# A change to a kernel

A Trainium2 kernel in Tile. Each change is traced through the code before it is run; then its result is given, and at the end why.

## The inputs

From the reference program:

~~~python
kernel_name = 'mk_seq_preln_d1_jaxref_r4_e4cb5b'
~~~

The reference program's inputs, by name, type and shape:

~~~text
L0_attn_x: float32 [8, 1024, 256]
L0_attn_ln1_g: float32 [256]
L0_attn_ln1_b: float32 [256]
L0_attn_ln2_g: float32 [256]
L0_attn_ln2_b: float32 [256]
L0_attn_Wr: float32 [256, 256]
L0_attn_Ww: float32 [256, 256]
L0_attn_Wk: float32 [256, 256]
L0_attn_Wv: float32 [256, 256]
L0_attn_Wo: float32 [256, 256]
L0_attn_time_decay: float32 [256]
L0_attn_time_first: float32 [256]
L0_attn_Wkey: float32 [1024, 256]
L0_attn_Wval: float32 [256, 1024]
L0_attn_Wrec: float32 [256, 256]
L0_ffn_expert_sel: float32 [32, 256]
L0_ffn_keys: float32 [32, 256, 128]
L0_ffn_values: float32 [32, 128, 256]
~~~

## The kernel

This version passes the check below.

~~~python
from contextlib import ExitStack
import concourse.bass as bass
import concourse.tile as tile
from concourse import mybir
from concourse._compat import with_exitstack
from concourse.masks import make_identity
F32 = mybir.dt.float32
BF16 = mybir.dt.bfloat16
U32 = mybir.dt.uint32
I32 = mybir.dt.int32
AF = mybir.ActivationFunctionType
ALU = mybir.AluOpType
AX = mybir.AxisListType
PSUM = bass.MemoryType.PSUM
DRAM = bass.MemoryType.DRAM
ET = mybir.EngineType
P = 128
EPS = 1e-5
WKV_EPS = 1e-8
TOP = 4
PAD = 4
TAGS = 8
NOWHERE = float(1 << 20)
RUN = 8
TS = 256
GROUPS = ((12, 6, 1.8, 4, 0.8), (4, 4, 1.0, 2, 1.0))
@with_exitstack
def rwkv_then_routed_experts(
    ctx: ExitStack,
    tc: tile.TileContext,
    x: bass.AP,
    cols: bass.AP,
    w_att: bass.AP,
    w_key: bass.AP,
    w_val: bass.AP,
    w_sel: bass.AP,
    w_exp: bass.AP,
    out: bass.AP,
):
    nc = tc.nc
    B, S, D = x.shape
    F = w_key.shape[-1]
    NE = w_exp.shape[1]
    KC = D // P
    FC = F // P
    TB = 512
    NT = TB // P
    NB = S // TB
    SJ = TS // P
    DX = D + TAGS
    EW = KC * P + D
    const = ctx.enter_context(tc.tile_pool(name="const", bufs=1))
    keep = ctx.enter_context(tc.tile_pool(name="keep", bufs=1))
    p1 = ctx.enter_context(tc.tile_pool(name="p1", bufs=1))
    p2 = ctx.enter_context(tc.tile_pool(name="p2", bufs=2))
    p3 = ctx.enter_context(tc.tile_pool(name="p3", bufs=3))
    p4 = ctx.enter_context(tc.tile_pool(name="p4", bufs=4))
    p16 = ctx.enter_context(tc.tile_pool(name="p16", bufs=16))
    ps_a = ctx.enter_context(tc.tile_pool(name="ps_a", bufs=4, space=PSUM))
    ps_c = ctx.enter_context(tc.tile_pool(name="ps_c", bufs=4, space=PSUM))
    dram = ctx.enter_context(tc.tile_pool(name="dram", bufs=1, space=DRAM))
    blocks = [(b, n) for b in range(B) for n in range(NB)]
    groups, first = [], 0
    for size, *_ in GROUPS:
        groups.append(list(range(first, first + size)))
        first += size
    assert first == len(blocks)
    group_of = {i: g for g, members in enumerate(groups) for i in members}
    def load(i):
        b, n = blocks[i]
        xt = p3.tile([P, NT, D], F32, tag="x", name=f"x_{i}")
        nc.sync.dma_start(out=xt, in_=x[b, n * TB : (n + 1) * TB, :].rearrange("(t p) d -> p t d", p=P))
        return xt
    mine = {}
    def fetch_block(i):
        mine[i] = {"x": load(i)}
    fetch_block(0)
    ident = const.tile([P, P], F32, name="ident")
    make_identity(nc, ident)
    nhalf = const.tile([P, 2 * NT], F32, name="nhalf")
    nc.gpsimd.memset(nhalf, -0.5)
    csb = const.tile([P, 5, KC], F32, name="csb")
    nc.scalar.dma_start(out=csb, in_=cols)
    att = const.tile([P, 6, KC, D], F32, name="att")
    for m in (1, 2, 3, 0, 4, 5):
        nc.scalar.dma_start(out=att[:, m], in_=w_att[m].rearrange("(c p) e -> p c e", p=P))
    fetch_block(1)
    wkey = const.tile([P, KC, F], F32, name="wkey")
    nc.sync.dma_start(out=wkey, in_=w_key.rearrange("(c p) f -> p c f", p=P))
    wval = const.tile([P, FC, D], F32, name="wval")
    nc.sync.dma_start(out=wval, in_=w_val.rearrange("(c p) d -> p c d", p=P))
    wsel = const.tile([P, KC, NE], F32, name="wsel")
    nc.scalar.dma_start(out=wsel, in_=w_sel.rearrange("(c p) e -> p c e", p=P))
    wexp = const.tile([P, NE, EW], F32, name="wexp")
    def load_experts(part):
        es = slice(part * NE // 4, (part + 1) * NE // 4)
        tc.keep_in_program_order(nc.sync.dma_start(out=wexp[:, es], in_=w_exp[:, es]))
    W_R, W_W, W_K, W_V, W_O, W_REC = range(6)
    edec = const.tile([P, KC], F32, name="edec")
    nc.scalar.activation(edec, csb[:, 4, :], AF.Exp)
    ones = const.tile([P, P], BF16, name="ones")
    nc.gpsimd.memset(ones, 1.0)
    before = const.tile([P, P], BF16, name="before")
    nc.gpsimd.affine_select(
        before, ones, pattern=[[1, P]], compare_op=ALU.is_gt, fill=0.0, base=0, channel_multiplier=-1
    )
    region1, xs, ys, n_tiles, regions = [], [], [], [], []
    for g, members in enumerate(groups):
        gt = len(members) * TB
        r = const.tile([P, NE], F32, name=f"region1_{g}")
        nc.gpsimd.iota(
            r,
            pattern=[[gt + TS, NE]],
            base=TS + 1,
            channel_multiplier=0,
            allow_small_or_imprecise_dtypes=True,
        )
        region1.append(r)
        n_tiles.append(gt * TOP // TS + NE // 2)
        regions.append(NE * (gt + TS))
        xs.append(dram.tile([regions[g] + TS, DX], F32, name=f"xs_{g}"))
        ys.append(dram.tile([gt * TOP, D], F32, name=f"ys_{g}"))
    tile_no = const.tile([P, 1], F32, name="tile_no")
    nc.gpsimd.iota(
        tile_no, pattern=[[0, 1]], base=0, channel_multiplier=1, allow_small_or_imprecise_dtypes=True
    )
    place = const.tile([P, NT], F32, name="place")
    nc.gpsimd.iota(
        place,
        pattern=[[TOP * P, NT]],
        base=0,
        channel_multiplier=TOP,
        allow_small_or_imprecise_dtypes=True,
    )
    acc_d = [dram.tile([TB, D], F32, name=f"acc_{i}") for i in range(len(blocks))]
    def apart(kind, g, ins):
        key = f"{kind}_{g}"
        tc.declare_no_dep(ins.ins, group=key, reason="the rows are disjoint")
        tc.add_to_no_dep_group(key, ins.ins)
    def clear(g):
        zeros = p2.tile([P, DX], F32, tag="g", name=f"zeros_{g}")
        nc.gpsimd.memset(zeros, 0.0)
        nc.gpsimd.memset(zeros[:, D : D + 1], NOWHERE)
        front_rows = xs[g][: regions[g], :].rearrange("(e r) d -> e r d", e=NE)[:, :TS, :]
        fills = []
        for j in range(SJ):
            fills.append(
                nc.sync.dma_start(
                    out=front_rows[:, j * P : (j + 1) * P, :].rearrange("e p d -> p e d"),
                    in_=zeros[:, None, :].to_broadcast([P, NE, DX]),
                )
            )
            fills.append(
                nc.sync.dma_start(
                    out=xs[g][regions[g] + j * P : regions[g] + (j + 1) * P, :], in_=zeros
                )
            )
        for fill in fills:
            apart("scatter", g, fill)
    def after_first_norm(ins):
        tc.add_manual_dep(
            ins.ins,
            mine[0]["c_made"].ins.name,
            mybir.DependencyInfo(mybir.DependencyClass.NoSync, mybir.DependencyReason.DATA),
            reason="the norm goes first",
        )
    def moments(src, i, k):
        mv = p2.tile([P, NT, 2], F32, tag="mv", name=f"mv_{i}_{k}")
        for t in range(NT):
            st = p3.tile([P, 6], F32, tag="st", name=f"st_{i}_{k}_{t}")
            first = nc.vector.bn_stats(st, src[:, t, :])
            if i == 2 and k == "a" and t == 0:
                after_first_norm(first)
            nc.vector.bn_aggr(mv[:, t, :], st)
        return mv
    def rsqrt(ve, i, k):
        n = ve.shape[-1]
        if i < 2 and k == "ab":
            rs = p2.tile([P, n], F32, tag=f"rs_{k}", name=f"rs_{i}_{k}")
            nc.gpsimd.tensor_tensor(rs, ve, nhalf, ALU.pow)
            return rs
        bits = p2.tile([P, n], I32, tag=f"bits_{n}", name=f"bits_{i}_{k}")
        nc.vector.tensor_scalar(bits, ve.bitcast(I32), 1, None, ALU.logical_shift_right)
        rs = p2.tile([P, n], F32, tag=f"rs_{k}", name=f"rs_{i}_{k}")
        nc.vector.tensor_scalar(rs.bitcast(I32), bits, -1.0, float(0x5F3759DF), ALU.mult, ALU.add)
        step = p2.tile([P, n], F32, tag=f"step_{n}", name=f"step_{i}_{k}")
        for _ in range(3):
            nc.vector.tensor_tensor(step, ve, rs, ALU.mult)
            nc.vector.scalar_tensor_tensor(step, step, -0.5, rs, ALU.mult, ALU.mult)
            nc.vector.scalar_tensor_tensor(rs, step, 1.5, rs, ALU.add, ALU.mult)
        return rs
    def transposed(src, c, i, k):
        ps = ps_a.tile([P, TB], F32, tag="a", name=f"tr_{i}_{k}_{c}")
        for t in range(NT):
            nc.tensor.transpose(ps[:, t * P : (t + 1) * P], src[:, t, c * P : (c + 1) * P], ident)
        return ps
    def project(w, rhs, i, k):
        ps = ps_a.tile([P, TB], F32, tag="a", name=f"pj_{i}_{k}")
        for c in range(KC):
            nc.tensor.matmul(ps, w(c), rhs[:, c, :], start=(c == 0), stop=(c == KC - 1))
        return ps
    counted = {}
    routed = {}
    stores = {g: [] for g in range(len(groups))}
    def norm_a(i):
        m = mine[i]
        x = m["x"]
        mv = moments(x, i, "a")
        ve = p2.tile([P, 2 * NT], F32, tag="ve_ab", name=f"ve_{i}_ab")
        nc.vector.tensor_scalar(ve[:, :NT], mv[:, :, 1], EPS, None, ALU.add)
        nc.vector.tensor_scalar(ve[:, NT:], mv[:, :, 1], 1.0 + EPS, EPS * EPS, ALU.mult, ALU.add)
        rs = rsqrt(ve, i, "ab")
        nb = p2.tile([P, NT], F32, tag="nb_b", name=f"nb_{i}_b")
        nc.vector.scalar_tensor_tensor(nb, mv[:, :, 0], -1.0, rs[:, NT:], ALU.mult, ALU.mult)
        m["b"] = rs[:, NT:], nb
        xa = m["xa"] = p2.tile([P, NT, D], F32, tag="xa", name=f"xa_{i}")
        for t in range(NT):
            nc.vector.tensor_scalar(
                xa[:, t, :], x[:, t, :], mv[:, t, 0:1], rs[:, t : t + 1], ALU.subtract, ALU.mult
            )
    def norm_b(i):
        m = mine[i]
        m["xn1"] = p2.tile([P, NT, D], F32, tag="xn", name=f"xn1_{i}")
        apply(m["x"], m["xn1"], *m["b"])
    def turn_b(i):
        m = mine[i]
        xT = p3.tile([P, KC, TB], F32, tag="xT", name=f"xT1_{i}")
        for c in range(KC):
            ps = transposed(m["xn1"], c, i, "b")
            nc.scalar.activation(
                xT[:, c, :], ps, AF.Identity, bias=csb[:, 1, c : c + 1], scale=csb[:, 0, c : c + 1]
            )
        m["xT1"] = xT
    def mix_wk(i, c):
        m = mine[i]
        if c == 0:
            m["rw"] = p1.tile([P, KC, TB], F32, tag="rw", name=f"rw_{i}")
            m["tail"] = p2.tile([P, 2, KC], F32, tag="tail", name=f"tail_{i}")
        es = slice(c * P, (c + 1) * P)
        ps = project(lambda k: att[:, W_W, k, es], m["xT1"], i, f"w{c}")
        ek = p2.tile([P, TB], F32, tag="ek", name=f"ek_{i}_{c}")
        nc.scalar.activation(ek, ps, AF.Exp)
        ps = project(lambda k: att[:, W_K, k, es], m["xT1"], i, f"k{c}")
        nc.vector.tensor_tensor(ek, ps, ek, ALU.subtract)
        nc.scalar.activation(ek, ek, AF.Exp)
        m["ek", c] = ek
    def mix_vr(i, c):
        m = mine[i]
        es = slice(c * P, (c + 1) * P)
        ps = project(lambda k: att[:, W_V, k, es], m["xT1"], i, f"v{c}")
        ev = p2.tile([P, TB], F32, tag="ev", name=f"ev_{i}_{c}")
        nc.vector.tensor_tensor(ev, ps, m["ek", c], ALU.mult)
        ps = project(lambda k: att[:, W_R, k, es], m["xT1"], i, f"r{c}")
        nc.scalar.activation(m["rw"][:, c, :], ps, AF.Exp, scale=-1.0)
        m["ev", c] = ev
    def mix_scan(i, c):
        n = blocks[i][1]
        m = mine[i]
        ek, ev, rc, tail = m["ek", c], m["ev", c], m["rw"][:, c, :], m["tail"]
        last = mine[i - 1]["tail"] if n else None
        num0 = last[:, 0, c : c + 1] if n else 0.0
        den0 = last[:, 1, c : c + 1] if n else 0.0
        decay = edec[:, c : c + 1].to_broadcast([P, TB])
        nc.vector.tensor_tensor_scan(ek, decay, ek, den0, ALU.mult, ALU.add)
        nc.vector.tensor_tensor_scan(ev, decay, ev, num0, ALU.mult, ALU.add)
        if n + 1 < NB:
            nc.vector.tensor_copy(tail[:, 0, c : c + 1], ev[:, TB - 1 : TB])
            nc.vector.tensor_copy(tail[:, 1, c : c + 1], ek[:, TB - 1 : TB])
        nc.vector.tensor_scalar(rc, rc, 1.0, None, ALU.add)
        nc.vector.scalar_tensor_tensor(rc, ek, WKV_EPS, rc, ALU.add, ALU.mult)
        inverse = nc.vector.reciprocal(rc, rc)
        if i == 1 and c == 0:
            after_first_norm(inverse)
        nc.vector.tensor_tensor(rc, ev, rc, ALU.mult)
    def mix_out(i):
        m = mine[i]
        rw = m["rw"]
        for h in range(NT // 2):
            ps = ps_a.tile([P, 2, D], F32, tag="a", name=f"tm_{i}_{h}")
            for j in range(2):
                t = 2 * h + j
                for c in range(KC):
                    nc.tensor.matmul(
                        ps[:, j, :],
                        rw[:, c, t * P : (t + 1) * P],
                        att[:, W_O, c, :],
                        start=(c == 0),
                        stop=(c == KC - 1),
                    )
            half = m["xa"][:, 2 * h : 2 * h + 2, :]
            nc.vector.tensor_tensor(half, ps, half, ALU.add)
    def scale_shift(src, i, k):
        mv = moments(src, i, k)
        ve = p2.tile([P, NT], F32, tag="ve", name=f"ve_{i}_{k}")
        nc.vector.tensor_scalar(ve, mv[:, :, 1], EPS, None, ALU.add)
        rs = rsqrt(ve, i, k)
        nb = p2.tile([P, NT], F32, tag=f"nb_{k}", name=f"nb_{i}_{k}")
        mine[i][f"{k}_made"] = nc.vector.scalar_tensor_tensor(
            nb, mv[:, :, 0], -1.0, rs, ALU.mult, ALU.mult
        )
        return rs, nb
    def apply(src, dst, rs, nb):
        for t in range(NT):
            tc.keep_in_program_order(
                nc.scalar.activation(
                    dst[:, t, :D], src[:, t, :], AF.Identity, bias=nb[:, t : t + 1], scale=rs[:, t : t + 1]
                )
            )
    def norm_c(i):
        m = mine[i]
        m["c"] = scale_shift(m["xa"], i, "c")
    def add_mix(i):
        m = mine[i]
        nc.vector.tensor_tensor(m["x"], m["x"], m["xa"], ALU.add)
    def apply_c(i):
        m = mine[i]
        m["xn2"] = p2.tile([P, NT, D], F32, tag="xn", name=f"xn2_{i}")
        apply(m["xa"], m["xn2"], *m["c"])
    def turn_c(i):
        m = mine[i]
        xT = p3.tile([P, KC, TB], F32, tag="xT", name=f"xT2_{i}")
        for c in range(KC):
            ps = transposed(m["xn2"], c, i, "c")
            nc.scalar.activation(
                xT[:, c, :], ps, AF.Identity, bias=csb[:, 3, c : c + 1], scale=csb[:, 2, c : c + 1]
            )
        m["xT2"] = xT
    def receptance(i):
        m = mine[i]
        xT = m["xT2"]
        m["sg"] = []
        for h in range(NT // 2):
            ps = ps_a.tile([P, 2, D], F32, tag="a", name=f"rec_{i}_{h}")
            for j in range(2):
                t = 2 * h + j
                for c in range(KC):
                    nc.tensor.matmul(
                        ps[:, j, :],
                        xT[:, c, t * P : (t + 1) * P],
                        att[:, W_REC, c, :],
                        start=(c == 0),
                        stop=(c == KC - 1),
                    )
            sg = p2.tile([P, 2, D], F32, tag="sg", name=f"sg_{i}_{h}")
            nc.scalar.activation(sg, ps, AF.Tanh, scale=0.5)
            m["sg"].append(sg)
        m["cm"] = [ps_c.tile([P, 2, D], F32, tag="c", name=f"cm_{i}_{h}") for h in range(NT // 2)]
    def keys_of(i, f):
        m = mine[i]
        ps = project(lambda k: wkey[:, k, f * P : (f + 1) * P], m["xT2"], i, f"f{f}")
        k2 = p3.tile([P, TB], F32, tag="k2", name=f"k2_{i}_{f}")
        nc.scalar.activation(k2, ps, AF.Relu)
        nc.scalar.activation(k2, k2, AF.Square)
        m["k2", f] = k2
    def values_of(i, f):
        m = mine[i]
        k2 = m.pop(("k2", f))
        for t in range(NT):
            nc.tensor.matmul(
                m["cm"][t // 2][:, t % 2, :],
                k2[:, t * P : (t + 1) * P],
                wval[:, f, :],
                start=(f == 0 and t % 2 == 0),
                stop=(f == FC - 1),
                skip_group_check=True,
            )
    def channel(i, f):
        keys_of(i, f)
        if f:
            values_of(i, f - 1)
    def channel_end(i):
        m = mine[i]
        values_of(i, FC - 1)
        for h in range(NT // 2):
            half = m["x"][:, 2 * h : 2 * h + 2, :]
            sg = m["sg"][h]
            nc.vector.scalar_tensor_tensor(sg, sg, 1.0, m["cm"][h], ALU.add, ALU.mult)
            nc.vector.scalar_tensor_tensor(half, sg, 0.5, half, ALU.mult, ALU.add)
        nc.sync.dma_start(out=acc_d[i].rearrange("(t p) d -> p t d", p=P), in_=m["x"])
    def norm_d(i):
        m = mine[i]
        m["d"] = scale_shift(m["x"], i, "d")
    def apply_d(i):
        m = mine[i]
        m["x3"] = p2.tile([P, NT, DX], F32, tag="x3", name=f"x3_{i}")
        apply(m["x"], m["x3"], *m["d"])
    def turn_d(i):
        m = mine[i]
        xT = p3.tile([P, KC, TB], F32, tag="xT", name=f"xT3_{i}")
        for c in range(KC):
            nc.scalar.copy(xT[:, c, :], transposed(m["x3"], c, i, "d"))
        m["xT3"] = xT
    def gates_of(i):
        m = mine[i]
        xT = m["xT3"]
        ps = ps_a.tile([P, NT, NE], F32, tag="a", name=f"lg_{i}")
        for t in range(NT):
            for c in range(KC):
                nc.tensor.matmul(
                    ps[:, t, :],
                    xT[:, c, t * P : (t + 1) * P],
                    wsel[:, c, :],
                    start=(c == 0),
                    stop=(c == KC - 1),
                )
        el = p1.tile([P, NT, NE], F32, tag="el", name=f"el_{i}")
        nc.scalar.activation(el, ps, AF.Exp, scale=-1.0)
        nc.vector.tensor_scalar(el, el, 1.0, None, ALU.add)
        ga = p2.tile([P, NT, NE + PAD], F32, tag="ga", name=f"ga_{i}")
        nc.vector.memset(ga[:, :, NE:], -1.0)
        nc.vector.reciprocal(ga[:, :, :NE], el)
        m8 = p2.tile([P, NT, 8], F32, tag="m8", name=f"m8_{i}")
        rp = p1.tile([P, NT, NE + PAD], F32, tag="rp", name=f"rp_{i}")
        for t in range(NT):
            nc.vector.max(m8[:, t, :], ga[:, t, :])
        nc.vector.memset(m8[:, :, TOP:], -1.0)
        for t in range(NT):
            nc.vector.match_replace(rp[:, t, :], m8[:, t, :], ga[:, t, :], -2.0)
        chosen = p2.tile([P, NT, NE], BF16, tag="chosen", name=f"chosen_{i}")
        nc.vector.tensor_tensor(chosen, ga[:, :, :NE], rp[:, :, :NE], ALU.not_equal)
        m["ga"], m["chosen"] = ga, chosen
    def rows_of(i):
        m = mine[i]
        g = group_of[i]
        chosen = m["chosen"]
        ps = ps_a.tile([P, NT, NE], F32, tag="a", name=f"rank_{i}")
        prior = counted.get(g)
        nc.tensor.matmul(ps, before, chosen, start=True, stop=False, skip_group_check=True)
        for s in range(1, NT):
            nc.tensor.matmul(
                ps[:, s:, :],
                ones,
                chosen[:, : NT - s, :],
                start=False,
                stop=(s == NT - 1 and prior is None),
                skip_group_check=True,
            )
        total = p2.tile([P, NT, NE], BF16, tag="total", name=f"total_{i}")
        if prior is not None:
            nc.tensor.matmul(ps, ones, prior, start=False, stop=True, skip_group_check=True)
        key = p2.tile([P, NT, NE], F32, tag="key", name=f"key_{i}")
        nc.vector.tensor_tensor(key, ps, region1[g][:, None, :].to_broadcast([P, NT, NE]), ALU.add)
        nc.vector.tensor_tensor(key, key, chosen, ALU.mult)
        k8 = p2.tile([P, NT, 8], F32, tag="k8", name=f"k8_{i}")
        for t in range(NT):
            nc.vector.max(k8[:, t, :], key[:, t, :])
        tc.keep_in_program_order(
            nc.vector.tensor_scalar(
                m["x3"][:, :, D], place, float(groups[g].index(i) * TB * TOP), None, ALU.add
            )
        )
        nc.vector.tensor_copy(m["x3"][:, :, D + 1 :], k8[:, :, : TAGS - 1])
        row = p2.tile([P, NT, TOP], U32, tag="row", name=f"row_{i}")
        nc.vector.tensor_scalar(row, k8[:, :, :TOP], -1.0, None, ALU.add)
        chosen_sum = p2.tile([P, NE], F32, tag="csum", name=f"csum_{i}")
        nc.vector.tensor_reduce(chosen_sum, chosen.rearrange("p t e -> p e t"), AX.X, ALU.add)
        if prior is not None:
            nc.vector.tensor_tensor(chosen_sum, chosen_sum, prior[:, 0, :], ALU.add)
        nc.vector.tensor_copy(total, chosen_sum[:, None, :].to_broadcast([P, NT, NE]))
        counted[g] = total
        m["row"], m["key"], m["k8"] = row, key, k8
    waiting = []
    own_names = set()
    def scatter(i):
        waiting.extend((i, t, k) for t in range(NT) for k in range(TOP))
    def behind_others(s):
        own_names.add(s.ins.name)
        for other in reversed(nc.cur_bb.bb.instructions):
            if other.engine == ET.Pool and other.name not in own_names:
                tc.add_manual_dep(
                    s.ins,
                    other.name,
                    mybir.DependencyInfo(mybir.DependencyClass.NoSync, mybir.DependencyReason.DATA),
                    reason="the norms go first",
                )
                return
    def post(count):
        for i, t, k in waiting[:count]:
            m = mine[i]
            g = group_of[i]
            s = nc.gpsimd.indirect_dma_start(
                out=xs[g],
                out_offset=bass.IndirectOffsetOnAxis(ap=m["row"][:, t, k : k + 1], axis=0),
                in_=m["x3"][:, t, :],
                in_offset=None,
            )
            apart("scatter", g, s)
            behind_others(s)
        del waiting[:count]
    def gates_by_row(i):
        m = mine[i]
        eq = p2.tile([P, NT, TOP, NE], F32, tag="ek", name=f"eq_{i}")
        gate = keep.tile([P, NT, TOP], F32, name=f"gate_{i}")
        each = [P, NT, TOP, NE]
        nc.vector.tensor_tensor(
            eq,
            m["key"][:, :, None, :].to_broadcast(each),
            m["k8"][:, :, :TOP, None].to_broadcast(each),
            ALU.is_equal,
        )
        nc.vector.tensor_tensor(eq, eq, m["ga"][:, :, None, :NE].to_broadcast(each), ALU.mult)
        nc.vector.tensor_reduce(gate, eq, AX.X, ALU.add)
        routed[i] = gate
    tables = {}
    blocks_over = []
    def tile_table(g):
        T = n_tiles[g]
        H = TS // 2
        assert T <= P
        scratch = p2.tile([P, NT * D], F32, tag="xn", name=f"scratch_{g}")
        taken = [0]
        def small(shape, name, dtype=F32):
            size = 1
            for n in shape:
                size *= n
            words = size // 2 if dtype == BF16 else size
            part = scratch[:, taken[0] : taken[0] + words]
            taken[0] += words
            part = part if dtype == F32 else part.bitcast(dtype)
            return part.rearrange("p (a b) -> p a b", a=shape[0]) if len(shape) == 2 else part
        ps = ps_a.tile([P, NE], F32, tag="a", name=f"count_{g}")
        nc.tensor.matmul(ps, ones, counted[g][:, 0, :], start=True, stop=True)
        up = small([NE], "up", I32)
        nc.vector.tensor_scalar(up, ps, float(H - 1), None, ALU.add)
        base = small([NE], "base")
        nc.vector.tensor_tensor(base, ps, region1[g], ALU.add)
        fh_i = small([2, NE], "fhi", I32)
        nc.vector.tensor_scalar(fh_i[:, 0, :], up, 8, None, ALU.logical_shift_right)
        nc.vector.tensor_scalar(fh_i[:, 1, :], up, 7, 1, ALU.logical_shift_right, ALU.bitwise_and)
        fh = small([2, NE], "fh")
        nc.vector.tensor_copy(fh, fh_i)
        one = small([NE], "one")
        nc.vector.memset(one, 1.0)
        end = small([2, NE], "end")
        for k in range(2):
            nc.vector.tensor_tensor_scan(end[:, k, :], one, fh[:, k, :], 0.0, ALU.mult, ALU.add)
        row = small([2, NE], "row")
        nc.vector.tensor_tensor(row[:, 0, :], end[:, 0, :], fh[:, 0, :], ALU.subtract)
        nc.vector.scalar_tensor_tensor(row[:, 0, :], row[:, 0, :], float(TS), base, ALU.mult, ALU.add)
        nc.vector.scalar_tensor_tensor(
            row[:, 1, :], fh[:, 0, :], float(-TS), base, ALU.mult, ALU.add
        )
        nc.vector.tensor_scalar(row[:, 0, :], row[:, 0, :], float(-TS - 1), None, ALU.add)
        nc.vector.tensor_scalar(row[:, 1, :], row[:, 1, :], float(H - TS - 1), None, ALU.add)
        rise = small([2, NE - 1], "rise")
        nc.vector.tensor_tensor(rise, row[:, :, 1:], row[:, :, : NE - 1], ALU.subtract)
        number = small([3], "number")
        nc.vector.tensor_copy(number[:, 0:1], tile_no)
        for k in range(2):
            nc.vector.tensor_scalar(
                number[:, 1 + k : 2 + k], tile_no, -2.0, float(2 * (T - 1) + k), ALU.mult, ALU.add
            )
        past = small([3, NE], "past")
        for k in range(3):
            nc.vector.tensor_scalar(
                past[:, k, :], end[:, min(k, 1), :], number[:, k : k + 1], None, ALU.is_le
            )
        what = small([2, 3], "what")
        nc.vector.tensor_reduce(what[:, 0, :], past, AX.X, ALU.add)
        nc.vector.tensor_scalar(what[:, 0, :], what[:, 0, :], float(NE - 1), None, ALU.min)
        climb = small([3, NE - 1], "climb")
        for k in range(3):
            nc.vector.tensor_tensor(
                climb[:, k, :], past[:, k, : NE - 1], rise[:, min(k, 1), :], ALU.mult
            )
        nc.vector.tensor_reduce(what[:, 1, :], climb, AX.X, ALU.add)
        for k in range(3):
            nc.vector.tensor_tensor(
                what[:, 1, k : k + 1], what[:, 1, k : k + 1], row[:, min(k, 1), 0:1], ALU.add
            )
        down = small([2], "down")
        nc.vector.tensor_scalar(down[:, 0:1], tile_no, float(TS), None, ALU.mult)
        nc.vector.tensor_scalar(down[:, 1:2], down[:, 0:1], float(H), None, ALU.add)
        nc.vector.tensor_tensor(what[:, 1, 0:1], what[:, 1, 0:1], down[:, 0:1], ALU.subtract)
        live = small([3], "live")
        nc.vector.tensor_scalar(live, past[:, :, NE - 1], -1.0, 1.0, ALU.mult, ALU.add)
        say = small([2, 2], "say")
        nc.vector.tensor_copy(say[:, 0, :], what[:, 0, 1:])
        half = small([2], "half")
        nc.vector.tensor_scalar(half, what[:, 1, 1:], float(-regions[g]), None, ALU.add)
        nc.vector.tensor_tensor(half, half, live[:, 1:], ALU.mult)
        nc.vector.tensor_scalar(say[:, 1, :], half, float(regions[g]), None, ALU.add)
        whole = small([2, 2], "whole")
        nc.vector.tensor_copy(whole, what[:, :, 0:1].to_broadcast([P, 2, 2]))
        nc.vector.tensor_scalar(whole[:, 1, 1:], whole[:, 1, 1:], float(H), None, ALU.add)
        nc.vector.tensor_tensor(whole, whole, say, ALU.subtract)
        nc.vector.scalar_tensor_tensor(
            say, whole, live[:, 0:1], say, ALU.mult, ALU.add
        )
        yield
        stride = len(groups[g]) * TB + TS
        diag = small([2, P], "diag", BF16)
        ps = ps_a.tile([P, 2, P], F32, tag="a", name=f"all_{g}")
        for k in range(2):
            nc.vector.tensor_scalar(diag[:, k, :], ident, say[:, 0, k : k + 1], None, ALU.mult)
        nc.tensor.matmul(ps, ones, diag, start=True, stop=True)
        limit = p1.tile([P, 2, P], F32, tag="limit", name=f"limit_{g}")
        nc.vector.tensor_scalar(limit, ps, float(stride), float(stride + TS // 2), ALU.mult, ALU.add)
        ps = ps_a.tile([4, P], F32, tag="a", name=f"tr_say_{g}")
        nc.tensor.transpose(ps, say.rearrange("p a b -> p (a b)"), ident)
        table = keep.tile([4, P], I32, name=f"table_{g}")
        nc.vector.tensor_copy(table, ps)
        tables[g] = table, limit
    WHY = "made from counts that sum to the group's choices"
    def experts(g, pause):
        table, limit = tables[g]
        T = n_tiles[g]
        EXPERT, ROW = range(0, 4, 2)
        most = {EXPERT: NE - 1, ROW: regions[g]}
        whole_only = T - NE // 2
        ahead = {}
        def value(t, column, half, engine):
            start = t - t % RUN if t < whole_only else t - (t - whole_only) % RUN
            if (engine, start, column, half) not in ahead:
                stop = min(start + RUN, whole_only if t < whole_only else T)
                _, ahead[engine, start, column, half] = nc.values_load_multi_w_load_instructions(
                    table[column + half : column + half + 1, start:stop],
                    engines=[engine],
                    min_val=0,
                    max_val=most[column],
                    skip_runtime_bounds_check_because=WHY,
                )
            return ahead[engine, start, column, half][t - start]
        def parts(t):
            return [(0, 0, SJ)] if t < whole_only else [(j, j, j + 1) for j in range(SJ)]
        latest = {}
        def pinned(ins):
            before_it = latest.get(ins.ins.engine)
            if before_it is not None:
                tc.add_manual_dep(
                    ins.ins,
                    before_it,
                    mybir.DependencyInfo(mybir.DependencyClass.NoSync, mybir.DependencyReason.DATA),
                    reason="the tiles keep their order",
                )
            latest[ins.ins.engine] = ins.ins.name
            return ins
        def fetch(t):
            tag = "xT" if blocks_over and t % 2 else "xg"
            xg = p3.tile([P, SJ, DX], F32, tag=tag, name=f"xg_{g}_{t}")
            for half, j0, j1 in parts(t):
                at = value(t, ROW, half, ET.SP)
                n = j1 - j0
                source = xs[g][bass.ds(at, n * P), :].rearrange("(p j) d -> p j d", j=n)
                nc.sync.dma_start(out=xg[:, j0:j1, :], in_=source)
            return xg
        def places(t, xg):
            later = p2.tile([P, SJ, TOP], F32, tag="later", name=f"later_{g}_{t}")
            pinned(
                nc.vector.tensor_tensor(
                    later,
                    xg[:, :, D + 1 : D + 1 + TOP],
                    limit[:, :, t : t + 1].to_broadcast([P, SJ, TOP]),
                    ALU.is_gt,
                )
            )
            order = p2.tile([P, SJ], F32, tag="order", name=f"order_{g}_{t}")
            pinned(nc.vector.tensor_reduce(order, later, AX.X, ALU.add))
            to = p16.tile([P, SJ], U32, tag="to", name=f"to_{g}_{t}")
            pinned(nc.vector.tensor_tensor(to, order, xg[:, :, D], ALU.add))
            return to
        def keys(t):
            ks = []
            for half, _, _ in parts(t):
                e = value(t, EXPERT, half, ET.DVE)
                key = p4.tile([P, KC * P], F32, tag="key", name=f"key_{g}_{t}_{half}")
                pinned(nc.vector.tensor_copy(key, wexp[:, bass.ds(e, 1), : KC * P]))
                ks.append(key)
            return ks
        def turn(t, xg):
            ps = ps_a.tile([P, KC, TS], F32, tag="a", name=f"trx_{g}_{t}")
            for c in range(KC):
                for j in range(SJ):
                    last = pinned(
                        nc.tensor.transpose(
                            ps[:, c, j * P : (j + 1) * P], xg[:, j, c * P : (c + 1) * P], ident
                        )
                    )
            return ps, last
        def hidden(t, xgT, ks):
            ps = ps_a.tile([P, TS], F32, tag="a", name=f"ph_{g}_{t}")
            for key, (_, j0, j1) in zip(ks, parts(t)):
                cols = slice(j0 * P, j1 * P)
                for c in range(KC):
                    last = pinned(
                        nc.tensor.matmul(
                            ps[:, cols],
                            key[:, c * P : (c + 1) * P],
                            xgT[:, c, cols],
                            start=(c == 0),
                            stop=(c == KC - 1),
                        )
                    )
            return ps, last
        def result(t, hs):
            ps = ps_c.tile([P, SJ, D], F32, tag="c", name=f"po_{g}_{t}")
            for half, j0, j1 in parts(t):
                e = value(t, EXPERT, half, ET.PE)
                for j in range(j0, j1):
                    last = pinned(
                        nc.tensor.matmul(
                            ps[:, j, :],
                            hs[:, j * P : (j + 1) * P],
                            wexp[:, bass.ds(e, 1), KC * P :],
                            start=True,
                            stop=True,
                        )
                    )
            return ps, last
        def send(yg, to):
            for j in range(SJ):
                s = nc.gpsimd.indirect_dma_start(
                    out=ys[g],
                    out_offset=bass.IndirectOffsetOnAxis(ap=to[:, j : j + 1], axis=0),
                    in_=yg[:, j, :],
                    in_offset=None,
                    bounds_check=len(groups[g]) * TB * TOP - 1,
                    oob_is_err=False,
                )
                apart("store", g, s)
        def after(ins, pe):
            if pinned(ins) and pe is not None:
                tc.add_manual_dep(
                    ins.ins,
                    pe.ins.name,
                    mybir.DependencyInfo(mybir.DependencyClass.Sync, mybir.DependencyReason.DATA),
                    reason="one signal for three stages",
                )
        fetched, turned, made, ks, to = {}, {}, {}, {}, {}
        STAGE = 2
        coming = 0
        for step in range(T + 2 * STAGE):
            while coming < min(T, step + (5 if blocks_over else 3)):
                fetched[coming] = fetch(coming)
                coming += 1
            if step == 0:
                for _ in range(pause):
                    yield
            r, h = step - 2 * STAGE, step - STAGE
            signal = None
            if 0 <= r < T:
                po, signal = result(r, made.pop(r))
            if 0 <= h < T:
                ph, signal = hidden(h, turned.pop(h), ks.pop(h))
            if step < T:
                xg = fetched.pop(step)
                trx, signal = turn(step, xg)
            if step < T:
                xgT = turned[step] = p3.tile([P, KC, TS], F32, tag="xgT", name=f"xgT_{g}_{step}")
                move = nc.scalar.copy if g else nc.vector.tensor_copy
                after(move(xgT, trx), signal)
                to[step] = places(step, xg)
            if step < T:
                ks[step] = keys(step)
            if 0 <= h < T:
                hs = made[h] = p3.tile([P, TS], F32, tag="hs", name=f"hs_{g}_{h}")
                after(nc.scalar.activation(hs, ph, AF.Relu), signal)
            if 0 <= r < T:
                tag = "k2" if blocks_over and r % 2 else "yg"
                yg = p3.tile([P, SJ, D], F32, tag=tag, name=f"yg_{g}_{r}")
                after(nc.scalar.copy(yg, po), signal)
                send(yg, to.pop(r))
            yield
    def combine(g):
        parts = [(i, t) for i in groups[g] for t in range(NT)]
        got, sums = [], {}
        def begin(j):
            i, t = parts[j]
            if t == 0:
                sums[i] = p3.tile([P, NT, D], F32, tag="x", name=f"ac_{i}")
                nc.sync.dma_start(out=sums[i], in_=acc_d[i].rearrange("(t p) d -> p t d", p=P))
        def gather(j):
            i, t = parts[j]
            tags = ("g", "xn", "xa") if blocks_over else ("g",)
            g4 = p2.tile([P, TOP, D], F32, tag=tags[j % len(tags)], name=f"g_{i}_{t}")
            first = TOP * (groups[g].index(i) * TB + t * P)
            rows = ys[g][first : first + TOP * P, :].rearrange("(p k) d -> p k d", k=TOP)
            nc.sync.dma_start(out=g4, in_=rows)
            got.append((j, [g4[:, k, :] for k in range(TOP)]))
        def add():
            j, rows = got.pop(0)
            i, t = parts[j]
            ac = sums[i][:, t, :]
            for k, gk in enumerate(rows):
                nc.vector.scalar_tensor_tensor(
                    ac, gk, routed[i][:, t, k : k + 1], ac, ALU.mult, ALU.add
                )
            return j
        def end(j):
            i, t = parts[j]
            b, n = blocks[i]
            if i == total_blocks - 1:
                rows = out[b, n * TB + t * P : n * TB + (t + 1) * P, :]
                nc.sync.dma_start(out=rows, in_=sums[i][:, t, :])
            elif t == NT - 1:
                rows = out[b, n * TB : (n + 1) * TB, :].rearrange("(t p) d -> p t d", p=P)
                nc.sync.dma_start(out=rows, in_=sums[i])
        begin(0)
        yield
        added = []
        for j in range(len(parts)):
            if j + 1 < len(parts):
                begin(j + 1)
            gather(j)
            while len(got) > (5 if blocks_over else 1):
                added.append(add())
            while len(added) > 1:
                end(added.pop(0))
            yield
        while got or added:
            if got:
                added.append(add())
            if len(added) > 1 or not got:
                end(added.pop(0))
            yield
    total_blocks = len(blocks)
    background = []
    def advance():
        post(1)
        for entry in list(background):
            entry[1] += 1.0
            while entry[1] > 0.0:
                try:
                    entry[1] -= 1.0 / next(entry[0])
                except StopIteration:
                    background.remove(entry)
                    break
    def drain():
        while background:
            advance()
    def beside(stream):
        next(stream)
        background.append([stream, 0.0])
    def do(piece, i, *args):
        if 0 <= i < total_blocks:
            piece(i, *args)
    def period(i):
        do(norm_d, i - 1)
        if i:
            do(mix_wk, i + 1, 0)
        advance()
        do(turn_c, i)
        if i:
            do(mix_vr, i + 1, 0)
        advance()
        do(apply_d, i - 1)
        do(fetch_block, i + 2)
        do(receptance, i)
        advance()
        do(channel, i, 0)
        if i:
            do(mix_scan, i + 1, 0)
        advance()
        if i:
            do(mix_wk, i + 1, 1)
        do(turn_d, i - 1)
        do(norm_a, i + 2)
        advance()
        do(channel, i, 1)
        advance()
        if i:
            do(mix_vr, i + 1, 1)
        advance()
        do(channel, i, 2)
        do(mix_scan, i + 1, 1)
        advance()
        do(gates_of, i - 1)
        do(channel, i, 3)
        do(norm_b, i + 2)
        advance()
        do(channel, i, 4)
        advance()
        do(mix_out, i + 1)
        do(norm_c, i + 1)
        advance()
        do(channel, i, 5)
        do(rows_of, i - 1)
        do(scatter, i - 1)
        do(turn_b, i + 2)
        advance()
        do(channel, i, 6)
        do(add_mix, i + 1)
        advance()
        do(channel, i, 7)
        do(gates_by_row, i - 1)
        advance()
        do(apply_c, i + 1)
        do(channel_end, i)
        advance()
    STEPS = 16
    norm_a(0)
    norm_b(0)
    turn_b(0)
    mix_wk(0, 0)
    mix_vr(0, 0)
    norm_a(1)
    mix_wk(0, 1)
    mix_scan(0, 0)
    mix_vr(0, 1)
    norm_b(1)
    mix_scan(0, 1)
    turn_b(1)
    clear(0)
    mix_wk(1, 0)
    mix_vr(1, 0)
    mix_out(0)
    norm_c(0)
    mix_wk(1, 1)
    mix_vr(1, 1)
    apply_c(0)
    add_mix(0)
    mix_scan(1, 0)
    done = set()
    def expert_group(g, wait, tiles, pause, sums):
        making = tile_table(g)
        next(making)
        for _ in range(wait):
            yield 1.0
        for _ in making:
            pass
        while g and ("tiles", g - 1) not in done:
            yield 1.0
        for _ in experts(g, 0 if g else 4):
            yield tiles
        done.add(("tiles", g))
        for _ in range(pause):
            yield 1.0
        while g and ("sums", g - 1) not in done:
            yield 1.0
        for _ in combine(g):
            yield sums
        done.add(("sums", g))
    for i in range(total_blocks + 1):
        for g, (size, *pace) in enumerate(GROUPS):
            if i == groups[g][-1] + 2:
                post(len(waiting))
                beside(expert_group(g, *pace))
        period(i)
        if i + 1 < len(groups):
            clear(i + 1)
        elif 2 <= i < 6:
            load_experts(i - 2)
    blocks_over.append(True)
    post(len(waiting))
    beside(expert_group(len(groups) - 1, *GROUPS[-1][1:]))
    drain()
def kernel(
    L0_attn_x, L0_attn_ln1_g, L0_attn_ln1_b, L0_attn_ln2_g, L0_attn_ln2_b, L0_attn_Wr, L0_attn_Ww,
    L0_attn_Wk, L0_attn_Wv, L0_attn_Wo, L0_attn_time_decay, L0_attn_time_first, L0_attn_Wkey,
    L0_attn_Wval, L0_attn_Wrec, L0_ffn_expert_sel, L0_ffn_keys, L0_ffn_values,
):
    import numpy as np
    import concourse.bacc as bacc
    from concourse.bass_utils import run_bass_kernel_spmd
    a = np.asarray
    x = a(L0_attn_x)
    D = x.shape[-1]
    vectors = (L0_attn_ln1_g, L0_attn_ln1_b, L0_attn_ln2_g, L0_attn_ln2_b, L0_attn_time_decay)
    weights = (L0_attn_Wr, L0_attn_Ww, L0_attn_Wk, L0_attn_Wv, L0_attn_Wo, L0_attn_Wrec)
    keys = a(L0_ffn_keys)
    NE, _, ES = keys.shape
    given = {
        "x": x,
        "cols": np.stack([a(v) for v in vectors]).reshape(len(vectors), D // P, P).transpose(2, 0, 1),
        "w_att": np.stack([a(w).T for w in weights]),
        "w_key": a(L0_attn_Wkey).T,
        "w_val": a(L0_attn_Wval).T,
        "w_sel": a(L0_ffn_expert_sel).T,
        "w_exp": np.concatenate(
            [
                keys.reshape(NE, D // P, P, ES).transpose(2, 0, 1, 3).reshape(P, NE, -1),
                a(L0_ffn_values).transpose(1, 0, 2),
            ],
            axis=-1,
        ),
    }
    nc = bacc.Bacc("TRN2", target_bir_lowering=False, num_devices=1)
    arrays, args = {}, []
    for name, v in given.items():
        v = np.ascontiguousarray(v)
        arrays[f"in_{name}"] = v
        args.append(nc.dram_tensor(f"in_{name}", v.shape, mybir.dt.from_np(v.dtype), kind="ExternalInput").ap())
    args.append(nc.dram_tensor("out_0", x.shape, F32, kind="ExternalOutput").ap())
    with tile.TileContext(nc) as tc:
        rwkv_then_routed_experts(tc, *args)
    r = run_bass_kernel_spmd(nc, [arrays], core_ids=[0])
    return r.results[0]["out_0"]
~~~

## The check

Each version is built for the chip and then run in the instruction-level simulator with its race detector on. The run must end, and the outputs must be finite and agree with the reference within bounds. A version can fail by a data race, a semaphore race, a deadlock, NaN or inf, wrong values, a read of memory that it has not written, or a refusal by the build. The simulator fills memory that was never written with NaN and refuses most reads of bytes that still belong to an earlier tile. Tile gives a tile its slot at its first write; tiles of one tag take their slots in the order in which the code first writes them, while other ready work may be reordered; a deadlock over slots is found when the kernel is built.

## Change 1, to the kernel above

~~~diff
--- before.py
+++ after.py
@@ -189,6 +189,11 @@
             nc.vector.scalar_tensor_tensor(step, step, -0.5, rs, ALU.mult, ALU.mult)
             nc.vector.scalar_tensor_tensor(rs, step, 1.5, rs, ALU.add, ALU.mult)
         return rs
+    beat = []
+    def act(*args, **kwargs):
+        ins = nc.scalar.activation(*args, **kwargs)
+        beat[:] = [ins]
+        return ins
     def transposed(src, c, i, k):
         ps = ps_a.tile([P, TB], F32, tag="a", name=f"tr_{i}_{k}_{c}")
         for t in range(NT):
@@ -227,7 +232,7 @@
         xT = p3.tile([P, KC, TB], F32, tag="xT", name=f"xT1_{i}")
         for c in range(KC):
             ps = transposed(m["xn1"], c, i, "b")
-            nc.scalar.activation(
+            act(
                 xT[:, c, :], ps, AF.Identity, bias=csb[:, 1, c : c + 1], scale=csb[:, 0, c : c + 1]
             )
         m["xT1"] = xT
@@ -239,10 +244,10 @@
         es = slice(c * P, (c + 1) * P)
         ps = project(lambda k: att[:, W_W, k, es], m["xT1"], i, f"w{c}")
         ek = p2.tile([P, TB], F32, tag="ek", name=f"ek_{i}_{c}")
-        nc.scalar.activation(ek, ps, AF.Exp)
+        act(ek, ps, AF.Exp)
         ps = project(lambda k: att[:, W_K, k, es], m["xT1"], i, f"k{c}")
         nc.vector.tensor_tensor(ek, ps, ek, ALU.subtract)
-        nc.scalar.activation(ek, ek, AF.Exp)
+        act(ek, ek, AF.Exp)
         m["ek", c] = ek
     def mix_vr(i, c):
         m = mine[i]
@@ -251,7 +256,7 @@
         ev = p2.tile([P, TB], F32, tag="ev", name=f"ev_{i}_{c}")
         nc.vector.tensor_tensor(ev, ps, m["ek", c], ALU.mult)
         ps = project(lambda k: att[:, W_R, k, es], m["xT1"], i, f"r{c}")
-        nc.scalar.activation(m["rw"][:, c, :], ps, AF.Exp, scale=-1.0)
+        act(m["rw"][:, c, :], ps, AF.Exp, scale=-1.0)
         m["ev", c] = ev
     def mix_scan(i, c):
         n = blocks[i][1]
@@ -302,7 +307,7 @@
     def apply(src, dst, rs, nb):
         for t in range(NT):
             tc.keep_in_program_order(
-                nc.scalar.activation(
+                act(
                     dst[:, t, :D], src[:, t, :], AF.Identity, bias=nb[:, t : t + 1], scale=rs[:, t : t + 1]
                 )
             )
@@ -321,7 +326,7 @@
         xT = p3.tile([P, KC, TB], F32, tag="xT", name=f"xT2_{i}")
         for c in range(KC):
             ps = transposed(m["xn2"], c, i, "c")
-            nc.scalar.activation(
+            act(
                 xT[:, c, :], ps, AF.Identity, bias=csb[:, 3, c : c + 1], scale=csb[:, 2, c : c + 1]
             )
         m["xT2"] = xT
@@ -342,15 +347,15 @@
                         stop=(c == KC - 1),
                     )
             sg = p2.tile([P, 2, D], F32, tag="sg", name=f"sg_{i}_{h}")
-            nc.scalar.activation(sg, ps, AF.Tanh, scale=0.5)
+            act(sg, ps, AF.Tanh, scale=0.5)
             m["sg"].append(sg)
         m["cm"] = [ps_c.tile([P, 2, D], F32, tag="c", name=f"cm_{i}_{h}") for h in range(NT // 2)]
     def keys_of(i, f):
         m = mine[i]
         ps = project(lambda k: wkey[:, k, f * P : (f + 1) * P], m["xT2"], i, f"f{f}")
         k2 = p3.tile([P, TB], F32, tag="k2", name=f"k2_{i}_{f}")
-        nc.scalar.activation(k2, ps, AF.Relu)
-        nc.scalar.activation(k2, k2, AF.Square)
+        act(k2, ps, AF.Relu)
+        act(k2, k2, AF.Square)
         m["k2", f] = k2
     def values_of(i, f):
         m = mine[i]
@@ -404,7 +409,7 @@
                     stop=(c == KC - 1),
                 )
         el = p1.tile([P, NT, NE], F32, tag="el", name=f"el_{i}")
-        nc.scalar.activation(el, ps, AF.Exp, scale=-1.0)
+        act(el, ps, AF.Exp, scale=-1.0)
         nc.vector.tensor_scalar(el, el, 1.0, None, ALU.add)
         ga = p2.tile([P, NT, NE + PAD], F32, tag="ga", name=f"ga_{i}")
         nc.vector.memset(ga[:, :, NE:], -1.0)
@@ -486,6 +491,12 @@
             )
             apart("scatter", g, s)
             behind_others(s)
+            tc.add_manual_dep(
+                s.ins,
+                beat[0].ins.name,
+                mybir.DependencyInfo(mybir.DependencyClass.Sync, mybir.DependencyReason.DATA),
+                reason="one by one beside other work",
+            )
         del waiting[:count]
     def gates_by_row(i):
         m = mine[i]
@@ -816,7 +827,7 @@
     total_blocks = len(blocks)
     background = []
     def advance():
-        post(1)
+        post(3 if waiting and group_of[waiting[0][0]] in begun else 1)
         for entry in list(background):
             entry[1] += 1.0
             while entry[1] > 0.0:
@@ -910,14 +921,17 @@
     apply_c(0)
     add_mix(0)
     mix_scan(1, 0)
-    done = set()
+    done, begun = set(), set()
     def expert_group(g, wait, tiles, pause, sums):
+        begun.add(g)
         making = tile_table(g)
         next(making)
         for _ in range(wait):
             yield 1.0
         for _ in making:
             pass
+        while any(group_of[i] == g for i, _, _ in waiting):
+            yield 1.0
         while g and ("tiles", g - 1) not in done:
             yield 1.0
         for _ in experts(g, 0 if g else 4):
@@ -933,7 +947,6 @@
     for i in range(total_blocks + 1):
         for g, (size, *pace) in enumerate(GROUPS):
             if i == groups[g][-1] + 2:
-                post(len(waiting))
                 beside(expert_group(g, *pace))
         period(i)
         if i + 1 < len(groups):
~~~

### Trace

1. Hunks in order.
 - `beat`/`act` wrap `nc.scalar.activation` and keep the latest instruction.
 - Nine call sites (`turn_b`, `mix_wk` twice, `mix_vr`, `apply`, `turn_c`, `receptance`, `keys_of` twice, `gates_of`) go through `act`. `turn_d` keeps `nc.scalar.copy`, so it never sets `beat`.
 - `post` adds a Sync edge from each scatter to `beat[0]`.
 - `advance` posts 3 instead of 1 when the head of `waiting` belongs to a begun group.
 - `expert_group` records `begun` and yields until no scatter of its group waits.
 - The loop's `post(len(waiting))` before `beside` is gone; the final one stays. No new tile, tag or shape appears.

2. New names. `beat` is filled before any `post`: `norm_b(0)` runs `apply`, which runs `act`, in the prologue, while the first `post` that has work comes in period 1. `act` returns the instruction that `apply` hands to `keep_in_program_order`. `begun` is assigned before any stream starts. `group_of[waiting[0][0]]` reads the first element of a triple, a block number. No undefined name remains.

3. Removed flush: could `experts(0)` read `xs_0` before all scatters are written in the code? At i=13 `beside` runs the table's first part, then `while any(group_of[i] == g for i, _, _ in waiting): yield 1.0` holds the stream. The `fetch` calls come after that loop, so every group 0 scatter is traced before the reads of `xs[0]`. The comprehension's `i` is local. For group 1, the retained final `post(len(waiting))` empties the list before its stream begins. Does the stream's loop end? `advance` posts 3 per call, and 23 scatters go in 8 calls. That side closes.

4. Rate of posting. `period` has 15 `advance()` calls; `scatter(i - 1)` adds 16 entries just before call 12. Period 1: 16 added, calls 12 to 15 post 4, 12 remain. Period 2: 11 posted before the addition, 1 left, plus 16 is 17, minus 4 is 13. So each period before 13 gains one entry: after period p, p + 11 remain. Start of period 9: 19, that is 16 of block 7 and 3 of block 6. Start of period 12: 22, that is 16 of block 10 and 6 of block 9. The new 3-per-call rate does not apply yet, because group 0 enters `begun` only at i=13.

5. What do those old scatters hold? Each reads `in_=m["x3"][:, t, :]`. Tag `x3` sits in `p2`, two slots, so `x3_11` takes the slot of `x3_9`. `apply_d(i - 1)` writes it after call 2 of period i. In period 12, `apply_d(11)` therefore stands in the code after two of block 9's six remaining scatters and before the other four. A release depends on all accessors of the tile, so the first write of `x3_11` must wait for those four. Is that alone a cycle? Without the new edge the scatters need only their data and, from `behind_others`, an ordering behind an earlier Pool instruction. They can run ahead of `apply_d(11)` although the code writes them later. Nothing circular there.

6. The new edge in period 12, call by call.
 - Call 3, after `receptance(12)`: `beat` is the Tanh of `sg_12_1`. It needs `xT2_12` and a `ps_a` tile, not `x3_11`.
 - Call 4, after `channel(12, 0)`: `beat` is the Square of `k2_12_0`; its `pj_12_f0` is first written before `turn_d`'s tiles in the code.
 - Call 5, after `mix_wk(13, 1)`, `turn_d(11)`, `norm_a(14)`: the last `act` is the second Exp of `mix_wk(13, 1)`, because `turn_d` uses `nc.scalar.copy`. Its PSUM tiles precede `turn_d`'s.
 - Call 6, after `channel(12, 1)`: `keys_of(12, 1)` ends with `act(k2, k2, AF.Square)`, so `beat` is the Square of `k2_12_1`. This call posts the sixth, last entry of block 9, (9, 3, 3).

7. Question: does the Square of `k2_12_1` need `x3_11`? By data, no: it needs the Relu, which needs `pj_12_f1`. By slots, yes. `project` takes `ps_a.tile(..., tag="a")`, and `transposed` takes the same tag. In the code `turn_d(11)` writes `tr_11_d_0` and following before `channel(12, 1)` writes `pj_12_f1`. Tiles of one tag are first written in code order, so the first matmul of `pj_12_f1` cannot precede the first transpose into `tr_11_d_0`, which reads `src[:, t, c * P : (c + 1) * P]` with `src = m["x3"]`, that is `x3_11`.

8. The chain closes:
 - scatter (9, 3, 3) waits for the Square of `k2_12_1`;
 - that waits for Relu and `pj_12_f1`;
 - `pj_12_f1` comes after the first write of `tr_11_d_0`;
 - the transpose reads `x3_11`, written by `apply_d(11)`;
 - `x3_11` needs the slot of `x3_9`, released only after scatter (9, 3, 3).
 The four `a` buffers do not help, since the order of first writes, not the number of slots, forms the link. The other slot of `x3` holds `x3_10`, whose 16 scatters stand behind block 9's in `waiting`, so it offers no way out either.

9. Could it bite earlier? In periods 9 to 11 the last scatter of the older block is posted at calls 3, 4 and 5. Those beats, as in step 6, have no tag `a` tile behind `turn_d`'s. They do stand after `apply_d` in ScalarE program order. If `keep_in_program_order` pins `apply`'s activations against all ScalarE work, period 9 would already be circular; that helper's body is not printed. The period 12 cycle needs no such reading.

10. Remaining places. The Sync edge from ScalarE to a Pool DMA is an ordinary wait; the Trainium skill's DMA page says that a semaphore wait happens on the issuing sequencer before dispatch, so it is legal. Rows of `row_i` also live in two slots: `row_11` is written in period 12 before call 12, after block 9's scatters, so no cycle there. Period 13, at 3 per call, posts the 7 left of block 10 by call 3, whose beat is again a Tanh.

11. Weighing. The stream hold keeps data order, and no operand is illegal. The slot cycle of step 8 follows from counts fixed in the code, on every schedule that respects first-write order within a tag. It would be met while the kernel is being built, before any value could be wrong. Forecast: a deadlock over the `x3` slot in period 12, found by the build.

Verdict before the run: it deadlocks (chance of passing: 6 in 100).

### Result

The version deadlocked.

~~~text
DeadlockException: Deadlock detected!
Tile x_14_5333 (needed by I-5334, InstDMACopy from kernel.py::72) is waiting for a slot of tag 'x' of pool 'p3' (bufs=3); all of that tag's slots are held by x_11_4059, x_12_4485, x_13_4907.
Tile ga_13_7347 (needed by I-7348, InstMemset from kernel.py::415) is waiting for a slot of tag 'ga' of pool 'p2' (bufs=2); all of that tag's slots are held by ga_11_5488, ga_12_6036.
Tile x3_11_5328 (needed by I-5329, InstActivation from kernel.py::194) is waiting for a slot of tag 'x3' of pool 'p2' (bufs=2); all of that tag's slots are held by x3_10_4902, x3_9_4480.
If the tiles on a line above must be live at the same time, raise bufs= for their tag or give some of them another tag.
  line 997, in kernel: with tile.TileContext(nc) as tc:
~~~

## Trying a fix

Step 8 found this fault: x3_11_5328, needed by I-5329, waits while x3_10_4902 and x3_9_4480 hold both slots. A repair must post block 9's scatters before apply_d(11), so that their beats precede it; period is the one place that knows that point.

~~~diff
--- before.py
+++ after.py
@@ -855,4 +855,5 @@
             do(mix_vr, i + 1, 0)
         advance()
+        post(sum(b < i - 2 for b, _, _ in waiting))
         do(apply_d, i - 1)
         do(fetch_block, i + 2)
~~~

Before apply_d(i - 1) takes the slot of x3_(i-3), every scatter of that block is now posted behind an activation that the code writes earlier. The count is one extra scatter in each of periods 9 to 12, so 19 entries remain at each start, and period 13's first call clears block 10. The row slots are reused later still. The remaining risk is another cycle through the Sync edges once the expert stream runs, or a slot order changed by its later start. Chance of passing: 85 in 100.

The patched version passed the check.

The pass confirms that nothing else failed behind the cycle; the patched version was not run on a chip. The patch cures the fault for the check. It gives up the pace of one scatter per call: the extra one shares call 2's beat. "A repair must post" is false, since an edge to an activation before `apply_d(11)` would also do, and so is "the one place": `apply_d` has `i` and could hold the line.

## Why change 1 failed

The rule comes from the check's text: tiles of one tag are first written in code order, and a slot deadlock is found when the kernel is built. A wait tied to later code can therefore close a cycle through a shared tag. Before the change the backlog of reads was the same, but without the Sync edge scatters could run ahead of their place in the code.

On a chip. The build stops while the instructions are being ordered, so no program exists and nothing reaches a chip.

The trace in hindsight. Steps 4 to 8 decided it. The message does not print the edge to the Square; that link is derived from the code. Its lines for tags `x` and `ga` are likely downstream of the `x3` wait.

Step 1 is false in "Nine call sites": its own list holds ten (`turn_b` 1, `mix_wk` 2, `mix_vr` 1, `apply` 1, `turn_c` 1, `receptance` 1, `keys_of` 2, `gates_of` 1).

Step 9 left open the unprinted body of `keep_in_program_order`. The first result settles it against a cycle in periods 9 to 11, because `x3_9` and `x3_10` got their slots. The patched version, which leaves that helper's use as it was, passed, so no second fault was hidden.

To carry over. When a change ties queued reads of a tile to later work, count the backlog period by period up to the last one, and check whether the instruction waited on follows, through data or through the first-write order of a shared tag, the write of a tile that needs the slot those reads hold.
